# Fused cross-attention and top-1 MoE feed-forward kernel in raw Bass: hand-placed semaphores, per-engine loops, and attention SBUF reused by the routed feed-forward stage

A Trainium2 kernel in raw Bass, reviewed for correctness before it was run.

## The reference

~~~python
import numpy as np
import jax
import jax.numpy as jnp
def _softmax(x, axis=-1):
    return jax.nn.softmax(x, axis=axis)
def _gelu(x):
    return jax.nn.gelu(x, approximate=True)
def _silu(x):
    return jax.nn.silu(x)
def _sigmoid(x):
    return jax.nn.sigmoid(x)
def _layernorm(x, axis=-1, eps=1e-05):
    m = jnp.mean(x, axis=axis, keepdims=True)
    v = jnp.var(x, axis=axis, keepdims=True)
    return (x - m) / jnp.sqrt(v + eps)
def _scatter_add(tgt, idx, src, axis=0):
    return tgt.at[idx].add(src)
def _segment_sum(src, seg, n):
    return jax.ops.segment_sum(src, seg, n)
kernel_name = 'mk_xattn_ffn_d1_seqx_r4_1a9166'
def setup_inputs(seed: int=0):
    np.random.seed(seed)
    _w = jnp.asarray
    def _rec_inputs():
        import jax
        import jax.numpy as jnp
        _rk = jax.random.key(seed)
        x = -0.0002928 + 1 * jax.random.normal(jax.random.fold_in(_rk, 1), (16, 100, 256), jnp.float32)
        _lenS = 100 - jax.random.randint(jax.random.fold_in(_rk, 7), (16,), 0, max(1, 100 // 4) + 1, jnp.int32)
        _lenS2 = 361 - jax.random.randint(jax.random.fold_in(_rk, 8), (16,), 0, max(1, 361 // 4) + 1, jnp.int32)
        _ctx_768P = jax.random.normal(jax.random.fold_in(_rk, 11), (16, 16, 192), jnp.float32)
        _ctx_768c = jax.random.dirichlet(jax.random.fold_in(_rk, 511), 0.3 * jnp.ones((16,), jnp.float32), (16, 361))
        _ctx_768t = jnp.einsum('bsk,bkd->bsd', _ctx_768c, _ctx_768P)
        _ctx_768t = _ctx_768t * jax.lax.rsqrt(jnp.mean(jnp.square(_ctx_768t)) + 1e-12) * 0.953939
        ctx_768 = 2.09791e-05 + 1.00001 * (_ctx_768t + 0.3 * jax.random.normal(jax.random.fold_in(_rk, 611), (16, 361, 192), jnp.float32))
        return (x, ctx_768)
    x, ctx_768 = _rec_inputs()
    def _L0_xattn_setup():
        import jax, jax.numpy as jnp
        import numpy as np
        B, LQ, LKV = (2, 512, 512)
        C, CTX, H, DK = (256, 192, 16, 64)
        SCALE = DK ** (-0.5)
        key = jax.random.key(seed)
        kx, ky, kq, kkv, kp, kb = jax.random.split(key, 6)
        return {'x': jax.random.normal(kx, (B, LQ, C), dtype=jnp.float32), 'y': jax.random.normal(ky, (B, LKV, CTX), dtype=jnp.float32), 'Wq': jax.random.normal(kq, (C, H * DK), dtype=jnp.float32) * C ** (-0.5), 'Wkv': jax.random.normal(kkv, (CTX, 2 * H * DK), dtype=jnp.float32) * CTX ** (-0.5), 'Wproj': jax.random.normal(kp, (H * DK, C), dtype=jnp.float32) * (H * DK) ** (-0.5), 'bproj': jax.random.normal(kb, (C,), dtype=jnp.float32) * 0.01}
    _L0_xattn_all = _L0_xattn_setup()
    _L0_xattn_in = {k: v for k, v in _L0_xattn_all.items() if k in ('Wq', 'Wkv', 'Wproj', 'bproj')}
    del _L0_xattn_all
    def _L0_ffn_setup():
        import jax, jax.numpy as jnp
        import numpy as np
        B, T, C, I, E = (4, 512, 256, 704, 7)
        def _swiglu(h, w1, w2, w3):
            return jax.nn.silu(h @ w1.T) * (h @ w3.T) @ w2.T
        key = jax.random.key(seed)
        ks = jax.random.split(key, 9)
        sc_c = 1.0 / np.sqrt(C)
        sc_i = 1.0 / np.sqrt(I)
        return {'x': jax.random.normal(ks[0], (B, T, C), jnp.float32), 'router_w': jax.random.normal(ks[1], (E, C), jnp.float32) * sc_c, 'routing_bias': jnp.zeros((E,), jnp.float32), 'sw1': jax.random.normal(ks[2], (I, C), jnp.float32) * sc_c, 'sw2': jax.random.normal(ks[3], (C, I), jnp.float32) * sc_i, 'sw3': jax.random.normal(ks[4], (I, C), jnp.float32) * sc_c, 'ew1': jax.random.normal(ks[5], (E, I, C), jnp.float32) * sc_c, 'ew2': jax.random.normal(ks[6], (E, C, I), jnp.float32) * sc_i, 'ew3': jax.random.normal(ks[7], (E, I, C), jnp.float32) * sc_c}
    _L0_ffn_all = _L0_ffn_setup()
    _L0_ffn_in = {k: v for k, v in _L0_ffn_all.items() if k in ('router_w', 'routing_bias', 'sw1', 'sw2', 'sw3', 'ew1', 'ew2', 'ew3')}
    del _L0_ffn_all
    return {'x': x, 'ctx_768': ctx_768, 'L0_xattn_Wq': _L0_xattn_in['Wq'], 'L0_xattn_Wkv': _L0_xattn_in['Wkv'], 'L0_xattn_Wproj': _L0_xattn_in['Wproj'], 'L0_xattn_bproj': _L0_xattn_in['bproj'], 'L0_ffn_router_w': _L0_ffn_in['router_w'], 'L0_ffn_routing_bias': _L0_ffn_in['routing_bias'], 'L0_ffn_sw1': _L0_ffn_in['sw1'], 'L0_ffn_sw2': _L0_ffn_in['sw2'], 'L0_ffn_sw3': _L0_ffn_in['sw3'], 'L0_ffn_ew1': _L0_ffn_in['ew1'], 'L0_ffn_ew2': _L0_ffn_in['ew2'], 'L0_ffn_ew3': _L0_ffn_in['ew3']}
def reference(x, ctx_768, L0_xattn_Wq, L0_xattn_Wkv, L0_xattn_Wproj, L0_xattn_bproj, L0_ffn_router_w, L0_ffn_routing_bias, L0_ffn_sw1, L0_ffn_sw2, L0_ffn_sw3, L0_ffn_ew1, L0_ffn_ew2, L0_ffn_ew3):
    import jax
    import jax.numpy as jnp
    def _L0_xattn_ref(x, y, Wq, Wkv, Wproj, bproj):
        import jax, jax.numpy as jnp
        import numpy as np
        B, LQ, LKV = (2, 512, 512)
        C, CTX, H, DK = (256, 192, 16, 64)
        SCALE = DK ** (-0.5)
        b, lq, _ = x.shape
        lkv = y.shape[1]
        q = (x @ Wq).reshape(b, lq, H, DK).transpose(0, 2, 1, 3)
        kv = (y @ Wkv).reshape(b, lkv, 2, H, DK).transpose(2, 0, 3, 1, 4)
        k, v = (kv[0], kv[1])
        atten = jax.nn.softmax(jnp.einsum('bhid,bhjd->bhij', q, k) * SCALE, axis=-1)
        res = jnp.einsum('bhij,bhjd->bhid', atten, v)
        res = res.transpose(0, 2, 1, 3).reshape(b, lq, H * DK)
        out = res @ Wproj + bproj
        return out
    def _L0_ffn_ref(x, router_w, routing_bias, sw1, sw2, sw3, ew1, ew2, ew3):
        import jax, jax.numpy as jnp
        import numpy as np
        B, T, C, I, E = (4, 512, 256, 704, 7)
        def _swiglu(h, w1, w2, w3):
            return jax.nn.silu(h @ w1.T) * (h @ w3.T) @ w2.T
        b, t, c = x.shape
        shared_out = _swiglu(x, sw1, sw2, sw3)
        logits = jnp.clip(x @ router_w.T + routing_bias, -50.0, 50.0)
        probs = jax.nn.sigmoid(logits)
        num_switched = 1
        topk_probs, topk_idx = jax.lax.top_k(probs, num_switched)
        topk_probs = jnp.clip(topk_probs, 1e-08, 1.0 - 1e-08)
        xf = x.reshape(-1, c)
        sel = topk_idx.reshape(-1)
        p = topk_probs.reshape(-1)
        switched = jnp.zeros_like(xf)
        n_experts = ew1.shape[0]
        for e in range(n_experts):
            y = _swiglu(xf, ew1[e], ew2[e], ew3[e])
            w = jnp.where(sel == e, p, 0.0)
            switched = switched + w[:, None] * y
        switched = switched.reshape(b, t, c)
        total_weight = 0.5 + topk_probs.sum(axis=-1)
        total_weight = jnp.clip(total_weight[..., None] + 1e-08, 0.5, 2.0)
        return 0.5 / total_weight * shared_out + switched / total_weight
    x = x + _L0_xattn_ref(_layernorm(x, axis=-1), ctx_768, L0_xattn_Wq, L0_xattn_Wkv, L0_xattn_Wproj, L0_xattn_bproj)
    x = x + _L0_ffn_ref(_layernorm(x, axis=-1), L0_ffn_router_w, L0_ffn_routing_bias, L0_ffn_sw1, L0_ffn_sw2, L0_ffn_sw3, L0_ffn_ew1, L0_ffn_ew2, L0_ffn_ew3)
    return x
_drawn_inputs = setup_inputs
def setup_inputs(seed=0):
    import zlib
    import numpy as np
    out = dict(_drawn_inputs(seed))
    spreads = {'L0_ffn_routing_bias': (0.0, 0.1)}
    factors = {}
    for name, (base, spread) in spreads.items():
        noise = np.random.default_rng([zlib.crc32(name.encode()), seed]).standard_normal(out[name].shape)
        drawn = base * np.exp(spread * noise) if base else spread * noise
        out[name] = jnp.asarray(drawn.astype(out[name].dtype))
    for name, factor in factors.items():
        out[name] = (out[name] * factor).astype(out[name].dtype)
    return out
~~~

## The kernel

A first version; none has passed the check yet.

The kernel runs layer norm, 16-head cross-attention, a second layer norm, a shared SwiGLU and a top-1 routed SwiGLU in one launch, with five engine programs ordered only by semaphores. K and V projections use float32r hi/lo splits, and attention is pipelined over 128 head-pair steps. Tokens are scattered into expert-sorted 128-row tiles in a zeroed DRAM buffer, processed per tile, and scatter-added onto a stored base. Attention buffers are released before the expert weights and routing buffers are allocated, so that both phases fit in SBUF.

~~~python
from contextlib import ExitStack
import numpy as np
import concourse.bass as bass
from concourse import mybir
F32 = mybir.dt.float32
F32R = mybir.dt.float32r
U32 = mybir.dt.uint32
I32 = mybir.dt.int32
ACT = mybir.ActivationFunctionType
ALU = mybir.AluOpType
AX = mybir.AxisListType
B, LQ, C = 16, 100, 256
LKV, CTX = 361, 192
H, DK = 16, 64
HD = H * DK
PAIRS = H // 2
STEPS = B * PAIRS
PER = 2 * PAIRS
CC = C // 128
LKE = LKV + 1
KT = 121
NKT = 3
LKP = KT * NKT
LKA = LKP + 1
SCALE = float(DK) ** -0.5
EPS = 1e-5
VU = 2 * NKT
E, I = 7, 704
IC = 6
IM = 640
IR = I - IM
T = 128
NT = (B * LQ + E * (T - 1)) // T
W13 = 2 * I
WROW = CC * W13 + IC * C
XW = C + 2
CHB = 4
CHN = CHB * LQ
CHUNKS = B // CHB
NC_ = (B * LQ + T - 1) // T
SATURATED = 16.64
SKIP = 8192.0
PARTS = dict(tri=LQ, ones=LQ, desc=E, jt=NC_, before=E * E, upto=E * E, tidx=NT, ids=B)
CN = sum(PARTS.values())
def const_slice(cst, name):
    at = 0
    for k, n in PARTS.items():
        if k == name:
            return cst[:, at:at + n]
        at += n
def constants():
    q = np.arange(LQ)
    e = np.arange(E)
    row = dict(desc=E - e, jt=T * np.arange(NC_), before=T * (e[None, :] < e[:, None]).reshape(-1),
               upto=(e[None, :] <= e[:, None]).reshape(-1), tidx=np.arange(NT))
    full = {k: np.broadcast_to(v, (LQ, v.size)) for k, v in row.items()}
    full |= dict(tri=q[:, None] < q[None, :], ones=np.ones((LQ, LQ)), ids=q[:, None] + LQ * np.arange(B)[None, :] + 1)
    return np.concatenate([full[k].astype(np.float32) for k in PARTS], axis=1)
def build(nc, x, ylay, wq, wkv, wproj, bproj, eye, router, rbias, experts, consts, out):
    xs_dram = nc.dram_tensor("xs_dram", (NT * T, XW), F32, kind="Internal").ap()
    with ExitStack() as ctx:
        def sb(name, shape, dt=F32):
            return ctx.enter_context(nc.sbuf_tensor(name, shape, dt))
        def sem(name):
            return ctx.enter_context(nc.semaphore(name))
        ident = sb("ident", [128, 128])
        x_sb = sb("x_sb", [LQ, B, C])
        bp_sb = sb("bp_sb", [LQ, C])
        xnT = sb("xnT", [128, CC, B * LQ])
        w_sh = sb("w_sh", [128, WROW])
        expo = sb("expo", [LQ, B])
        stats = sb("stats", [LQ, B, 6])
        mv = sb("mv", [LQ, B, 2])
        rstd = sb("rstd", [LQ, B])
        router_sb = sb("router_sb", [128, CC, E])
        rb_sb = sb("rb_sb", [LQ, E])
        cst = sb("cst", [LQ, CN])
        attention = ctx.enter_context(ExitStack())
        def sb(name, shape, dt=F32):
            return attention.enter_context(nc.sbuf_tensor(name, shape, dt))
        wq_sb = sb("wq_sb", [128, CC, HD])
        wp_sb = sb("wp_sb", [128, PAIRS, C])
        w_raw = w_sh[:, 0:4 * HD].rearrange("p (a n) -> p a n", a=2)
        wa_hi = sb("wa_hi", [128, 2 * HD], F32R)
        wa_lo = sb("wa_lo", [128, 2 * HD], F32R)
        wb_hi = sb("wb_hi", [128, 2 * HD], F32R)
        wb_lo = sb("wb_lo", [128, 2 * HD], F32R)
        y_raw = sb("y_raw", [128, 2, 2, LKA])
        ya_hi = sb("ya_hi", [128, 2, LKA], F32R)
        ya_lo = sb("ya_lo", [128, 2, LKA], F32R)
        yb_hl = sb("yb_hl", [128, 2, LKA], F32R)
        kT = sb("kT", [128, H, LKE], F32R)
        q_hi = sb("q_hi", [128, H, LQ], F32R)
        q_lo = sb("q_lo", [128, H, LQ], F32R)
        v_sb = sb("v_sb", [KT, 2, NKT, HD])
        probs = sb("probs", [LQ, 2, 2, LKA])
        nmax = sb("nmax", [LQ, 2, 2])
        rsum = sb("rsum", [LQ, 2, 2])
        rinv = sb("rinv", [LQ, 2, 2])
        pT = sb("pT", [KT, 2, NKT, 2, LQ])
        oT = sb("oT", [128, 2, LQ])
        xn = sb("xn", [LQ, 2, C])
        zeros = sb("zeros", [128, XW])
        one = sb("one", [128, 1])
        attention.close()
        def sb(name, shape, dt=F32):
            return ctx.enter_context(nc.sbuf_tensor(name, shape, dt))
        w_ex = sb("w_ex", [128, E, WROW])
        logit = sb("logit", [LQ, B, E])
        key = sb("key", [LQ, B, E])
        onehot = sb("onehot", [LQ, B, E])
        cum = sb("cum", [LQ, 2, B, E])
        cmp = sb("cmp", [LQ, E, max(NC_, E, NT)])
        tmp = sb("tmp", [LQ, B, E])
        small = sb("small", [LQ, 12, B])
        ntile = sb("ntile", [LQ, 4, E])
        pos = sb("pos", [LQ, B], U32)
        tile_ex = sb("tile_ex", [1, NT], I32)
        tile_exf = sb("tile_exf", [1, NT])
        xr = sb("xr", [LQ, B, XW])
        hT = sb("hT", [128, IC, CHN])
        silu = sb("silu", [128, I])
        xs = sb("xs", [T, 2, XW])
        xsT = sb("xsT", [128, 2, CC, T])
        y_out = sb("y_out", [T, 2, C])
        idx_f = sb("idx_f", [T, 2, 2])
        idx = sb("idx", [T, 2], U32)
        hT_flat = hT[:].rearrange("p m q -> p (m q)")
        h_rt = hT_flat[:, 0:I]
        hT_rt = [hT_flat[:, I + IC * T * i:I + IC * T * (i + 1)].rearrange("p (m q) -> p m q", m=IC) for i in range(2)]
        ps = ctx.enter_context(nc.psum_tensor("ps", [128, 8, 512], F32))
        ps_s, ps_t = ps[:, 0:2, :], ps[:, 2:4, :]
        ps_o, ps_y, ps_kq, ps_v = (ps[:, i, :] for i in range(4, 8))
        QO = 384
        ld_id, ld_x, ld_bp, ld_wq, ld_wkv, ld_wp = (sem(f"ld_{n}") for n in ("id", "x", "bp", "wq", "wkv", "wp"))
        y_loaded = [sem("y_loaded0"), sem("y_loaded1")]
        pads_ready, w_split, y_split = sem("pads_ready"), sem("w_split"), sem("y_split")
        bias_added = sem("bias_added")
        y_step = sem("y_step")
        stat_ready, aggr_ready, rstd_ready, xn_ready = sem("stat_ready"), sem("aggr_ready"), sem("rstd_ready"), sem("xn_ready")
        xt_ready, xnT_ready = sem("xt_ready"), sem("xnT_ready")
        scores_ready, nmax_ready, exp_done, rinv_ready, p_ready = (sem(n) for n in (
            "scores_ready", "nmax_ready", "exp_done", "rinv_ready", "p_ready"))
        pT_in_psum, pT_ready, pv_ready, o_ready, proj_ready, x1_ready = (sem(n) for n in (
            "pT_in_psum", "pT_ready", "pv_ready", "o_ready", "proj_ready", "x1_ready"))
        kq_in_psum, kq_hi_ready, kq_lo_ready, v_in_psum, v_ready = (sem(n) for n in (
            "kq_in_psum", "kq_hi_ready", "kq_lo_ready", "v_in_psum", "v_ready"))
        ld_router, ld_wsh, ld_wex, zero_ready, zero_done = (sem(n) for n in ("ld_router", "ld_wsh", "ld_wex", "zero_ready", "zero_done"))
        stats1, logits_in_psum, lmax_ready, prob_ready, onehot_ready, prefix_ready, tiles_known, pos_ready = (sem(n) for n in (
            "stats1", "logits_in_psum", "lmax_ready", "prob_ready", "onehot_ready", "prefix_ready", "tiles_known", "pos_ready"))
        gu_in_psum, silu_ready, h_ready, down_ready, xacc_ready = (sem(n) for n in (
            "gu_in_psum", "silu_ready", "h_ready", "down_ready", "xacc_ready"))
        base_stored, xs_written, dve_chain = sem("base_stored"), sem("xs_written"), sem("dve_chain")
        xs_loaded, y_added = [sem("xs_loaded0"), sem("xs_loaded1")], [sem("y_added0"), sem("y_added1")]
        xsT_in_psum, xsT_ready, rgu_in_psum, rsilu_ready, rh_ready, rhT_in_psum, rhT_ready, ry_in_psum, ry_ready, idx_ready = (sem(n) for n in (
            "xsT_in_psum", "xsT_ready", "rgu_in_psum", "rsilu_ready", "rh_ready", "rhT_in_psum", "rhT_ready", "ry_in_psum", "ry_ready", "idx_ready"))
        def each_tile(eng, step):
            step(0, 0)
            with eng.Fori(0, (NT - 3) // 2) as i:
                step(i * 2 + 1, 1)
                step(i * 2 + 2, 0)
            step(NT - 2, 1)
            step(NT - 1, 0)
            step(NT, 1)
        def tile_in(t, lag=0):
            return not isinstance(t, int) or 0 <= t - lag < NT
        block = ctx.enter_context(nc.Block())
        def each_step(eng, step, lead_in=None):
            for u in range(PER):
                step(0, u)
            with eng.Fori(1, B // 2 - 1) as it:
                for u in range(PER):
                    step(it, u)
            for u in range(PER + 3):
                step(B // 2 - 1, u)
        def static(it):
            return isinstance(it, int)
        def steps_left(it, u, lag=0):
            return not static(it) or 0 <= it * PER + u - lag < STEPS
        @block.sync
        def _(sp):
            sp.dma_start(x_sb[:], x.rearrange("b q c -> q b c")).then_inc(ld_x, 16)
            sp.dma_start(ident[:], eye).then_inc(ld_id, 16)
            sp.dma_start(w_raw[:], wkv).then_inc(ld_wkv, 16)
            sp.wait_ge(pads_ready, 1)
            sp.dma_start(y_raw[:, 0, :, 0:LKV], ylay[:, 0]).then_inc(y_loaded[0], 16)
            sp.dma_start(wq_sb[:], wq.rearrange("(k p) n -> p k n", p=128)).then_inc(ld_wq, 16)
            sp.dma_start(y_raw[:, 1, :, 0:LKV], ylay[:, 1]).then_inc(y_loaded[1], 16)
            sp.dma_start(bp_sb[:], bproj.partition_broadcast(LQ)).then_inc(ld_bp, 16)
            sp.dma_start(wp_sb[:], wproj.rearrange("(g p) n -> p g n", p=128)).then_inc(ld_wp, 16)
            sp.dma_start(router_sb[:], router.rearrange("(k p) e -> p k e", p=128)).then_inc(ld_router, 16)
            sp.dma_start(rb_sb[:], rbias.partition_broadcast(LQ)).then_inc(ld_router, 16)
            sp.dma_start(cst[:], consts).then_inc(ld_router, 16)
            sp.wait_ge(zero_ready, 1)
            sp.dma_start(xs_dram.rearrange("(t p) c -> p t c", p=T), zeros[:].unsqueeze(1).broadcast_to([T, NT, XW])).then_inc(zero_done, 16)
            sp.wait_ge(w_split, 2)
            sp.dma_start(w_sh[:], experts[0]).then_inc(ld_wsh, 16)
            def load_y(b, par):
                sp.wait_ge(y_split, b - 1)
                sp.dma_start(y_raw[:, par, :, 0:LKV], ylay[:, bass.ds(b, 1)].rearrange("p a k l -> p (a k) l")).then_inc(y_loaded[par], 16)
            with sp.Fori(1, B // 2) as it:
                for par in range(2):
                    load_y(2 * it + par, par)
            sp.wait_ge(x1_ready, B)
            for e in range(E):
                sp.dma_start(w_ex[:, e, :], experts[e + 1]).then_inc(ld_wex, 16)
            def store_base(c):
                sp.wait_ge(xacc_ready, c * CHB + CHB)
                sp.dma_start(out.rearrange("b q c -> q b c")[:, bass.ds(c * CHB, CHB), :], x_sb[:, bass.ds(c * CHB, CHB), :]).then_inc(base_stored, 16)
            with sp.Fori(0, CHUNKS) as c:
                store_base(c)
            sp.wait_ge(xs_written, 16 * B)
            def load_tile(t, par):
                if tile_in(t):
                    if not isinstance(t, int) or t >= 2:
                        sp.wait_ge(ry_ready, t - 1)
                    sp.dma_start(xs[:, par, :], xs_dram[bass.ds(t * T, T), :]).then_inc(xs_loaded[par], 16)
            each_tile(sp, load_tile)
        @block.gpsimd
        def _(pool):
            pool.memset(one[:], 1.0)
            pool.memset(y_raw[:], 0.0)
            pool.memset(probs[:], 0.0).then_inc(pads_ready, 1)
            pool.memset(zeros[:], 0.0).then_inc(zero_ready, 1)
            def split_y(b, par):
                pool.wait_ge(y_loaded[par], 8 * (b - par) + 16)
                pool.tensor_tensor(ya_hi[:, par, :], y_raw[:, par, 0, :], one[:].broadcast_to([128, LKA]), ALU.mult)
                pool.tensor_tensor(yb_hl[:, par, :], y_raw[:, par, 1, :], one[:].broadcast_to([128, LKA]), ALU.mult).then_inc(y_step, 1)
                pool.wait_ge(y_step, 2 * b + 1)
                pool.tensor_tensor(ya_lo[:, par, :], y_raw[:, par, 0, :], ya_hi[:, par, :].bitcast(F32), ALU.subtract).then_inc(y_step, 1)
                pool.wait_ge(y_step, 2 * b + 2)
                pool.tensor_tensor(yb_hl[64:128, par, :], y_raw[64:128, par, 1, :], yb_hl[64:128, par, :].bitcast(F32), ALU.subtract).then_inc(y_split, 1)
                pool.wait_ge(y_split, b + 1)
            pool.wait_ge(ld_wkv, 16)
            pool.tensor_copy(wa_hi[:], w_raw[:, 0, :])
            pool.tensor_copy(wb_hi[:], w_raw[:, 1, :]).then_inc(w_split, 1)
            pool.wait_ge(aggr_ready, 2)
            pool.tensor_tensor(rstd[:], rstd[:], expo[:], ALU.pow).then_inc(rstd_ready, 1)
            pool.wait_ge(w_split, 1)
            pool.tensor_tensor(wa_lo[:], w_raw[:, 0, :], wa_hi[:].bitcast(F32), ALU.subtract)
            pool.tensor_tensor(wb_lo[:], w_raw[:, 1, :], wb_hi[:].bitcast(F32), ALU.subtract).then_inc(w_split, 1)
            split_y(0, 0)
            split_y(1, 1)
            pool.wait_ge(ld_bp, 16)
            pool.wait_ge(xn_ready, B)
            for b in range(B):
                last = pool.tensor_tensor(x_sb[:, b, :], x_sb[:, b, :], bp_sb[:], ALU.add)
            last.then_inc(bias_added, 1)
            def step(it, u):
                n, buf = it * PER + u, u % 2
                if u % PAIRS == 1 and (not static(it) or it * 2 + u // PAIRS + 2 < B):
                    b = it * 2 + u // PAIRS
                    pool.wait_ge(kq_in_psum, PAIRS * b + PAIRS)
                    split_y(b + 2, u // PAIRS)
                if steps_left(it, u):
                    pool.wait_ge(rinv_ready, n + 1)
                    pool.tensor_tensor(probs[:, buf, :, 0:LKV], probs[:, buf, :, 0:LKV], rinv[:, buf, :].unsqueeze(2).broadcast_to([LQ, 2, LKV]), ALU.mult).then_inc(p_ready, 1)
            each_step(pool, step)
            pool.wait_ge(aggr_ready, 4)
            pool.tensor_tensor(rstd[:], rstd[:], expo[:], ALU.pow).then_inc(rstd_ready, 1)
            pool.wait_ge(zero_done, 16)
            pool.wait_ge(pos_ready, 1)
            for b in range(B):
                pool.indirect_dma_start(out=xs_dram, out_offset=bass.IndirectOffsetOnAxis(ap=pos[:, b:b + 1], axis=0),
                                        in_=xr[:, b, :], in_offset=None).then_inc(xs_written, 16)
            def add_tile(t, par):
                if tile_in(t):
                    pool.wait_ge(ry_ready, t + 1)
                    pool.wait_ge(base_stored, 16 * CHUNKS)
                    pool.indirect_dma_start(out=out.rearrange("b q c -> (b q) c"), out_offset=bass.IndirectOffsetOnAxis(ap=idx[:, par:par + 1], axis=0),
                                            in_=y_out[:, par, :], in_offset=None, bounds_check=B * LQ - 1, oob_is_err=False,
                                            compute_op=ALU.add).then_inc(y_added[par], 16)
            for t in range(NT):
                add_tile(t, t % 2)
            pool.wait_ge(y_added[0], 16 * ((NT + 1) // 2))
            pool.wait_ge(y_added[1], 16 * (NT // 2))
        @block.tensor
        def _(pe):
            pe.wait_ge(ld_id, 16)
            for b in range(B):
                pe.wait_ge(xn_ready, b + 1)
                if b >= 2:
                    pe.wait_ge(xnT_ready, b - 1)
                for k in range(CC):
                    last = pe.transpose(ps_t[:, b % 2, k * LQ:(k + 1) * LQ], xn[:, b % 2, k * 128:(k + 1) * 128], ident[:LQ, :LQ])
                last.then_inc(xt_ready, 1)
            def project_kq(b, g, par):
                cols = slice(g * 128, (g + 1) * 128)
                parts = ((wa_lo, ya_hi), (wa_hi, ya_lo), (wb_lo, yb_hl), (wb_hi, yb_hl), (wa_hi, ya_hi))
                for i, (w, y) in enumerate(parts):
                    pe.matmul(ps_kq[:, 0:LKE], w[:, cols], y[:, par, 0:LKE], start=i == 0, stop=i == 4)
                for k in range(CC):
                    last = pe.matmul(ps_kq[:, QO:QO + LQ], wq_sb[:, k, cols], xnT[:, k, bass.ds(b * LQ, LQ)], start=k == 0, stop=k == CC - 1)
                last.then_inc(kq_in_psum, 1)
            def project_v(i, par):
                j, half = i % NKT, i // NKT
                rows, cols = slice(j * KT, (j + 1) * KT), slice(HD + 512 * half, HD + 512 * half + 512)
                parts = ((ya_lo, wa_hi), (ya_hi, wa_lo), (yb_hl, wb_lo), (yb_hl, wb_hi), (ya_hi, wa_hi))
                for m, (y, w) in enumerate(parts):
                    last = pe.matmul(ps_v[:KT, :], y[:, par, rows], w[:, cols], start=m == 0, stop=m == 4)
                last.then_inc(v_in_psum, 1)
            pe.wait_ge(w_split, 2)
            pe.wait_ge(y_split, 1)
            pe.wait_ge(ld_wq, 16)
            pe.wait_ge(xnT_ready, B)
            for g in range(PAIRS):
                if g:
                    pe.wait_ge(kq_lo_ready, g)
                project_kq(0, g, 0)
                if g < VU:
                    if g:
                        pe.wait_ge(v_ready, g)
                    project_v(g, 0)
            def step(it, u):
                n, buf, g = it * PER + u, u % 2, u % PAIRS
                b, par = it * 2 + u // PAIRS, (u // PAIRS) % 2
                more = not static(it) or b + 1 < B
                if steps_left(it, u):
                    if static(it) and n:
                        pe.wait_ge(exp_done, n)
                    elif not static(it):
                        pe.wait_ge(exp_done, n)
                    if not more or (static(it) and it == 0 and u == 0):
                        pe.wait_ge(kq_lo_ready, n + 1)
                    for h in range(2):
                        for m, qq in enumerate((q_lo, q_hi)):
                            last = pe.matmul(ps_s[:LQ, h, 0:LKE], qq[:, 2 * g + h, :], kT[:, 2 * g + h, :], start=m == 0, stop=m == 1)
                    last.then_inc(scores_ready, 1)
                if steps_left(it, u, 2):
                    gv, pv = (u - 2) % PAIRS, ((u - 2) // PAIRS) % 2
                    pe.wait_ge(pT_ready, n - 1)
                    if not (static(it) and n < 3):
                        pe.wait_ge(o_ready, n - 2)
                    if static(it) and n == 2:
                        pe.wait_ge(v_ready, VU)
                    elif gv == 0:
                        pe.wait_ge(v_ready, VU * (it * 2 + u // PAIRS) + VU)
                    for j in range(NKT):
                        last = pe.matmul(ps_o[:, 0:2 * LQ], v_sb[:, pv, j, gv * 128:(gv + 1) * 128], pT[:, buf, j, :, :], start=j == 0, stop=j == NKT - 1)
                    last.then_inc(pv_ready, 1)
                if more and steps_left(it, u):
                    if g == 0:
                        pe.wait_ge(y_split, b + 2)
                    pe.wait_ge(kq_lo_ready, n + PAIRS)
                    project_kq(b + 1, g, 1 - par)
                if steps_left(it, u, 1):
                    pe.wait_ge(p_ready, n)
                    if static(it) and n == 1:
                        pass
                    elif not steps_left(it, u, 2):
                        pe.wait_ge(pT_ready, n - 1)
                    for h in range(2):
                        for j in range(NKT):
                            last = pe.transpose(ps_t[:KT, h, j * LQ:(j + 1) * LQ], probs[:, 1 - buf, h, j * KT:(j + 1) * KT], ident[:LQ, :LQ])
                    last.then_inc(pT_in_psum, 1)
                if more and 1 <= g < 1 + VU:
                    pe.wait_ge(v_ready, VU * (b + 1) + g - 1)
                    project_v(g - 1, 1 - par)
                if steps_left(it, u, 3):
                    go = (u - 3) % PAIRS
                    pe.wait_ge(o_ready, n - 2)
                    if static(it) and n == 3:
                        pe.wait_ge(ld_wp, 16)
                    elif go == 0:
                        pe.wait_ge(x1_ready, it * 2 + (u - 3) // PAIRS)
                    last = pe.matmul(ps_y[:LQ, 0:C], oT[:, 1 - buf, :], wp_sb[:, go, :], start=go == 0, stop=go == PAIRS - 1)
                    if go == PAIRS - 1:
                        last.then_inc(proj_ready, 1)
            each_step(pe, step)
            for b in range(B):
                pe.wait_ge(xn_ready, B + b + 1)
                if b >= 2:
                    pe.wait_ge(xnT_ready, B + b - 1)
                for k in range(CC):
                    last = pe.transpose(ps_t[:, b % 2, k * LQ:(k + 1) * LQ], xr[:, b, k * 128:(k + 1) * 128], ident[:LQ, :LQ])
                last.then_inc(xt_ready, 1)
            pe.wait_ge(ld_router, 48)
            for b in range(B):
                pe.wait_ge(xnT_ready, B + b + 1)
                for k in range(CC):
                    last = pe.matmul(ps[:LQ, 6, b * 8:b * 8 + E], xnT[:, k, b * LQ:(b + 1) * LQ], router_sb[:, k, :], start=k == 0, stop=k == CC - 1)
            last.then_inc(logits_in_psum, 1)
            pe.wait_ge(ld_wsh, 16)
            def shared_up(c, m):
                i = c * IC + m
                if not isinstance(i, int) or i >= 2:
                    pe.wait_ge(h_ready, i - 1)
                bank = 2 * (m % 2)
                for side in range(1 if m == IC - 1 else 2):
                    lo = 2 * IM if m == IC - 1 else side * IM + m * 128
                    for k in range(CC):
                        last = pe.matmul(ps[:, bank + side, 0:CHN], w_sh[:, k * W13 + lo:k * W13 + lo + 128],
                                         xnT[:, k, bass.ds(c * CHN, CHN)], start=k == 0, stop=k == CC - 1)
                last.then_inc(gu_in_psum, 1)
            def shared_down(c, first):
                pe.wait_ge(h_ready, c * IC + IC)
                for j in range(CHB):
                    if not (first and j < 2):
                        pe.wait_ge(xacc_ready, c * CHB + j - 1)
                    for m in range(IC):
                        rows = 128 if m < IC - 1 else IR
                        last = pe.matmul(ps[:LQ, 4 + j % 2, 0:C], hT[:rows, m, j * LQ:(j + 1) * LQ],
                                         w_sh[:rows, CC * W13 + m * C:CC * W13 + (m + 1) * C], start=m == 0, stop=m == IC - 1)
                    last.then_inc(down_ready, 1)
            shared_up(0, 0)
            pe.wait_ge(onehot_ready, 1)
            pe.matmul(ps[:LQ, 7, 0:B * E], const_slice(cst, "tri"), onehot[:].rearrange("p b e -> p (b e)"), start=True, stop=True)
            pe.matmul(ps[:LQ, 7, 128:128 + B * E], const_slice(cst, "ones"), onehot[:].rearrange("p b e -> p (b e)"), start=True, stop=True).then_inc(prefix_ready, 1)
            for m in range(1, IC):
                shared_up(0, m)
            shared_down(0, True)
            with pe.Fori(1, CHUNKS) as c:
                for m in range(IC):
                    shared_up(c, m)
                shared_down(c, False)
            pe.wait_ge(ld_wex, 16 * E)
            pe.wait_ge(xacc_ready, B)
            def transpose_tile(t, par):
                pe.wait_ge(xs_loaded[par], 8 * (t - par) + 16)
                for k in range(CC):
                    last = pe.transpose(ps[:, 6, k * T:(k + 1) * T], xs[:, par, k * 128:(k + 1) * 128], ident[:])
                last.then_inc(xsT_in_psum, 1)
            def expert_of(t):
                return pe.value_load(tile_ex[0:1, bass.ds(t, 1)], min_val=0, max_val=E - 1)
            def routed(t, par):
                if tile_in(t):
                    e = expert_of(t)
                    if not isinstance(t, int) or t > 0:
                        pe.wait_ge(rh_ready, t)
                    pe.wait_ge(xsT_ready, t + 1)
                    for lo, n in ((0, 512), (512, 128), (IM, 384), (IM + 384, 256), (2 * IM, 128)):
                        for k in range(CC):
                            last = pe.matmul(ps[:, lo // 512, lo % 512:lo % 512 + n], xsT[:, par, k, :],
                                             w_ex[:, bass.ds(e, 1), k * W13 + lo:k * W13 + lo + n].rearrange("p o n -> p (o n)"), start=k == 0, stop=k == CC - 1)
                    last.then_inc(rgu_in_psum, 1)
                if tile_in(t, 1):
                    e = expert_of(t - 1)
                    pe.wait_ge(rhT_ready, t)
                    if not isinstance(t, int) or t > 1:
                        pe.wait_ge(ry_ready, t - 1)
                    for m in range(IC):
                        rows = 128 if m < IC - 1 else IR
                        last = pe.matmul(ps[:, 5, 0:C], hT_rt[1 - par][:rows, m, :],
                                         w_ex[:rows, bass.ds(e, 1), CC * W13 + m * C:CC * W13 + (m + 1) * C].rearrange("p o n -> p (o n)"), start=m == 0, stop=m == IC - 1)
                    last.then_inc(ry_in_psum, 1)
                if tile_in(t, -1):
                    transpose_tile(t + 1, 1 - par)
                if tile_in(t):
                    pe.wait_ge(rh_ready, t + 1)
                    for m in range(IC):
                        cols = 128 if m < IC - 1 else IR
                        last = pe.transpose(ps[:cols, 3 + m // 4, (m % 4) * T:(m % 4 + 1) * T], h_rt[:, m * 128:m * 128 + cols], ident[:])
                    last.then_inc(rhT_in_psum, 1)
            transpose_tile(0, 0)
            pe.wait_ge(tiles_known, 1)
            each_tile(pe, routed)
        @block.scalar
        def _(act):
            for b in range(B):
                act.wait_ge(xt_ready, b + 1)
                act.activation(xnT[:, :, b * LQ:(b + 1) * LQ], ps_t[:, b % 2, 0:CC * LQ].rearrange("p (k q) -> p k q", k=CC), ACT.Copy).then_inc(xnT_ready, 1)
            def kq_hi(n1, g):
                act.wait_ge(kq_in_psum, n1)
                for h in range(2):
                    act.activation(kT[0:64, 2 * g + h, :], ps_kq[64 * h:64 * h + 64, 0:LKE], ACT.Copy)
                for h in range(2):
                    for half in range(2):
                        last = act.activation(q_hi[64 * half:64 * half + 64, 2 * g + h, :], ps_kq[64 * h:64 * h + 64, QO:QO + LQ], ACT.Copy, scale=SCALE)
                last.then_inc(kq_hi_ready, 1)
            def v_copy(n1, i, par):
                act.wait_ge(v_in_psum, n1)
                act.activation(v_sb[:, par, i % NKT, 512 * (i // NKT):512 * (i // NKT) + 512], ps_v[:KT, :], ACT.Copy).then_inc(v_ready, 1)
            for g in range(PAIRS):
                kq_hi(g + 1, g)
                if g < VU:
                    v_copy(g + 1, g, 0)
            def step(it, u):
                n, buf, g = it * PER + u, u % 2, u % PAIRS
                b, par = it * 2 + u // PAIRS, (u // PAIRS) % 2
                more = not static(it) or b + 1 < B
                if steps_left(it, u):
                    act.wait_ge(nmax_ready, n + 1)
                    for h in range(2):
                        last = act.activation(probs[:, buf, h, 0:LKV], ps_s[:LQ, h, 0:LKV], ACT.Exp, bias=nmax[:, buf, h:h + 1], scale=1.0, accum_out=rsum[:, buf, h:h + 1])
                    last.then_inc(exp_done, 1)
                if steps_left(it, u, 2):
                    act.wait_ge(pv_ready, n - 1)
                    for h in range(2):
                        last = act.activation(oT[64 * h:64 * h + 64, buf, :], ps_o[64 * h:64 * h + 64, h * LQ:(h + 1) * LQ], ACT.Copy)
                    last.then_inc(o_ready, 1)
                if more and steps_left(it, u):
                    kq_hi(n + PAIRS + 1, g)
                if more and 1 <= g < 1 + VU:
                    v_copy(VU * (b + 1) + g, g - 1, 1 - par)
            each_step(act, step)
            for b in range(B):
                act.wait_ge(xt_ready, B + b + 1)
                act.activation(xnT[:, :, b * LQ:(b + 1) * LQ], ps_t[:, b % 2, 0:CC * LQ].rearrange("p (k q) -> p k q", k=CC), ACT.Copy).then_inc(xnT_ready, 1)
            act.wait_ge(lmax_ready, 1)
            act.activation(small[:, 1, :], small[:, 0, :], ACT.Exp, scale=-1.0).then_inc(prob_ready, 1)
            def shared_silu(c, m):
                i = c * IC + m
                act.wait_ge(gu_in_psum, i + 1)
                if not isinstance(i, int) or i >= 1:
                    act.wait_ge(h_ready, i)
                rows = 128 if m < IC - 1 else IR
                act.activation(silu[:rows, 0:CHN], ps[:rows, 2 * (m % 2), 0:CHN], ACT.Silu).then_inc(silu_ready, 1)
            for m in range(IC):
                shared_silu(0, m)
            with act.Fori(1, CHUNKS) as c:
                for m in range(IC):
                    shared_silu(c, m)
            ps_flat = ps[:].rearrange("p k n -> p (k n)")
            def routed(t, par):
                if tile_in(t, 1):
                    act.wait_ge(rhT_in_psum, t)
                    hT_ps = ps_flat[:, 3 * 512:3 * 512 + IC * T].rearrange("p (m q) -> p m q", m=IC)
                    act.activation(hT_rt[1 - par][:, 0:IC - 1, :], hT_ps[:, 0:IC - 1, :], ACT.Copy)
                    act.activation(hT_rt[1 - par][:IR, IC - 1, :], hT_ps[:IR, IC - 1, :], ACT.Copy).then_inc(rhT_ready, 1)
                if tile_in(t):
                    act.wait_ge(rgu_in_psum, t + 1)
                    if not isinstance(t, int) or t > 0:
                        act.wait_ge(rh_ready, t)
                    act.activation(silu[:, 0:IM], ps_flat[:, 0:IM], ACT.Silu)
                    act.activation(silu[:, IM:I], ps_flat[:, 2 * IM:2 * IM + IR], ACT.Silu).then_inc(rsilu_ready, 1)
            each_tile(act, routed)
        @block.vector
        def _(dve):
            dve.memset(expo[:], -0.5)
            dve.wait_ge(ld_x, 16)
            for b in range(B):
                last = dve.bn_stats(stats[:, b, :], x_sb[:, b, :])
            last.then_inc(stat_ready, 1)
            dve.wait_ge(stat_ready, 1)
            for b in range(B):
                last = dve.bn_aggr(mv[:, b, :], stats[:, b, :])
            last.then_inc(aggr_ready, 1)
            dve.wait_ge(aggr_ready, 1)
            dve.tensor_scalar(rstd[:], mv[:, :, 1], EPS, None, ALU.add).then_inc(aggr_ready, 1)
            dve.wait_ge(rstd_ready, 1)
            for b in range(B):
                if b >= 2:
                    dve.wait_ge(xt_ready, b - 1)
                dve.tensor_scalar(xn[:, b % 2, :], x_sb[:, b, :], mv[:, b, 0:1], rstd[:, b:b + 1], ALU.subtract, ALU.mult).then_inc(xn_ready, 1)
            def kq_lo(n1, g):
                dve.wait_ge(kq_hi_ready, n1)
                for h in range(2):
                    dve.tensor_tensor(kT[64:128, 2 * g + h, :], ps_kq[64 * h:64 * h + 64, 0:LKE], kT[0:64, 2 * g + h, :].bitcast(F32), ALU.subtract)
                for h in range(2):
                    for half in range(2):
                        rows = slice(64 * half, 64 * half + 64)
                        last = dve.scalar_tensor_tensor(q_lo[rows, 2 * g + h, :], ps_kq[64 * h:64 * h + 64, QO:QO + LQ], SCALE, q_hi[rows, 2 * g + h, :].bitcast(F32), ALU.mult, ALU.subtract)
                last.then_inc(kq_lo_ready, 1)
            for g in range(PAIRS):
                kq_lo(g + 1, g)
            dve.wait_ge(pads_ready, 1)
            def step(it, u):
                n, buf, g = it * PER + u, u % 2, u % PAIRS
                b = it * 2 + u // PAIRS
                more = not static(it) or b + 1 < B
                if steps_left(it, u):
                    dve.wait_ge(scores_ready, n + 1)
                    dve.tensor_reduce(nmax[:, buf, :], ps_s[:LQ, :, 0:LKV], AX.X, ALU.max, negate=True).then_inc(nmax_ready, 1)
                    dve.wait_ge(exp_done, n + 1)
                    dve.reciprocal(rinv[:, buf, :], rsum[:, buf, :]).then_inc(rinv_ready, 1)
                if steps_left(it, u, 1):
                    dve.wait_ge(pT_in_psum, n)
                    dve.tensor_copy(pT[:, 1 - buf, :, :, :].rearrange("p j h q -> p h j q"), ps_t[:KT, :, 0:NKT * LQ].rearrange("p h (j q) -> p h j q", j=NKT)).then_inc(pT_ready, 1)
                if more and steps_left(it, u):
                    kq_lo(n + PAIRS + 1, g)
                if steps_left(it, u, 3) and (u - 3) % PAIRS == PAIRS - 1:
                    bo = it * 2 + (u - 3) // PAIRS
                    dve.wait_ge(proj_ready, bo + 1)
                    if static(it) and it == 0 and u == PAIRS + 2:
                        dve.wait_ge(bias_added, 1)
                    dve.tensor_tensor(x_sb[:, bass.ds(bo, 1), :].rearrange("p o c -> p (o c)"), x_sb[:, bass.ds(bo, 1), :].rearrange("p o c -> p (o c)"), ps_y[:LQ, 0:C], ALU.add).then_inc(x1_ready, 1)
                    dve.wait_ge(x1_ready, bo + 1)
                    dve.bn_stats(stats[:, bass.ds(bo, 1), :].rearrange("p o s -> p (o s)"), x_sb[:, bass.ds(bo, 1), :].rearrange("p o c -> p (o c)")).then_inc(stats1, 1)
            each_step(dve, step)
            def link(ins):
                chain[0] += 1
                ins.then_inc(dve_chain, 1)
                dve.wait_ge(dve_chain, chain[0])
            chain = [0]
            dve.wait_ge(stats1, B)
            for b in range(B):
                last = dve.bn_aggr(mv[:, b, :], stats[:, b, :])
            last.then_inc(aggr_ready, 1)
            dve.wait_ge(aggr_ready, 3)
            dve.tensor_scalar(rstd[:], mv[:, :, 1], EPS, None, ALU.add).then_inc(aggr_ready, 1)
            dve.wait_ge(rstd_ready, 2)
            for b in range(B):
                dve.tensor_scalar(xr[:, b, 0:C], x_sb[:, b, :], mv[:, b, 0:1], rstd[:, b:b + 1], ALU.subtract, ALU.mult).then_inc(xn_ready, 1)
            def over_e(v):
                return v.unsqueeze(2).broadcast_to([LQ, B, E])
            def over_b(v):
                return v.unsqueeze(1).broadcast_to([LQ, B, E])
            lmax, ex, kmax, dmax, prob, tw, cs, pos_f = (small[:, i, :] for i in range(8))
            desc = const_slice(cst, "desc")
            dve.wait_ge(logits_in_psum, 1)
            link(dve.tensor_tensor(logit[:], ps[:LQ, 6, 0:B * 8].rearrange("p (b e) -> p b e", b=B)[:, :, 0:E], over_b(rb_sb[:]), ALU.add))
            link(dve.tensor_scalar(logit[:], logit[:], 50.0, -50.0, ALU.min, ALU.max))
            dve.tensor_reduce(lmax, logit[:], AX.X, ALU.max).then_inc(lmax_ready, 1)
            dve.wait_ge(lmax_ready, 1)
            dve.tensor_scalar(key[:], logit[:], SATURATED, None, ALU.min)
            link(dve.tensor_scalar(kmax, lmax, SATURATED, None, ALU.min))
            link(dve.tensor_tensor(tmp[:], key[:], over_e(kmax), ALU.is_equal))
            link(dve.tensor_tensor(tmp[:], tmp[:], over_b(desc), ALU.mult))
            link(dve.tensor_reduce(dmax, tmp[:], AX.X, ALU.max))
            dve.tensor_tensor(onehot[:], over_b(desc), over_e(dmax), ALU.is_equal).then_inc(onehot_ready, 1)
            dve.wait_ge(prob_ready, 1)
            link(dve.tensor_scalar(ex, ex, 1.0, None, ALU.add))
            link(dve.reciprocal(prob, ex))
            link(dve.tensor_scalar(prob, prob, 1e-8, 1.0, ALU.max, ALU.min))
            link(dve.tensor_scalar(tw, prob, 0.5, 1e-8, ALU.add, ALU.add))
            link(dve.tensor_scalar(tw, tw, 0.5, 2.0, ALU.max, ALU.min))
            link(dve.reciprocal(tw, tw))
            link(dve.tensor_scalar(cs, tw, 0.5, None, ALU.mult))
            link(dve.tensor_tensor(xr[:, :, C], prob, tw, ALU.mult))
            link(dve.tensor_copy(xr[:, :, C + 1], const_slice(cst, "ids")))
            dve.wait_ge(prefix_ready, 1)
            before = ps[:LQ, 7, 0:B * E].rearrange("p (b e) -> p b e", b=B)
            count = ps[:LQ, 7, 128:128 + B * E].rearrange("p (b e) -> p b e", b=B)
            link(dve.tensor_copy(cum[:, 0], count))
            side, s = 0, 1
            while s < B:
                dve.tensor_copy(cum[:, 1 - side, 0:s, :], cum[:, side, 0:s, :])
                link(dve.tensor_tensor(cum[:, 1 - side, s:B, :], cum[:, side, s:B, :], cum[:, side, 0:B - s, :], ALU.add))
                side, s = 1 - side, 2 * s
            upto, ranks = cum[:, side], cum[:, 1 - side]
            tiles, start_row, end_tile = (ntile[:, i, :] for i in range(3))
            link(dve.tensor_tensor(cmp[:, :, 0:NC_], upto[:, B - 1, :].unsqueeze(2).broadcast_to([LQ, E, NC_]),
                                   const_slice(cst, "jt").unsqueeze(1).broadcast_to([LQ, E, NC_]), ALU.is_gt))
            link(dve.tensor_reduce(tiles, cmp[:, :, 0:NC_], AX.X, ALU.add))
            for name, to in (("before", start_row), ("upto", end_tile)):
                link(dve.tensor_tensor(cmp[:, :, 0:E], const_slice(cst, name).rearrange("p (a b) -> p a b", a=E),
                                       tiles.unsqueeze(1).broadcast_to([LQ, E, E]), ALU.mult))
                link(dve.tensor_reduce(to, cmp[:, :, 0:E], AX.X, ALU.add))
            over = cmp[:].rearrange("p a b -> p (a b)")[0:1, 0:NT * E].rearrange("p (t e) -> p t e", t=NT)
            link(dve.tensor_tensor(over, end_tile[0:1].unsqueeze(1).broadcast_to([1, NT, E]),
                                   const_slice(cst, "tidx")[0:1].unsqueeze(2).broadcast_to([1, NT, E]), ALU.is_le))
            link(dve.tensor_reduce(tile_exf[:], over, AX.X, ALU.add))
            dve.tensor_scalar(tile_ex[:], tile_exf[:], float(E - 1), None, ALU.min).then_inc(tiles_known, 1)
            link(dve.tensor_tensor(ranks, upto, before, ALU.add))
            link(dve.tensor_tensor(ranks, ranks, count, ALU.subtract))
            link(dve.tensor_tensor(ranks, ranks, over_b(start_row), ALU.add))
            link(dve.tensor_tensor(ranks, ranks, onehot[:], ALU.mult))
            link(dve.tensor_reduce(pos_f, ranks, AX.X, ALU.add))
            dve.tensor_copy(pos[:], pos_f).then_inc(pos_ready, 1)
            def shared_h(c, m):
                dve.wait_ge(silu_ready, c * IC + m + 1)
                if m < IC - 1:
                    dve.tensor_tensor(hT[:, m, :], silu[:, 0:CHN], ps[:, 2 * (m % 2) + 1, 0:CHN], ALU.mult).then_inc(h_ready, 1)
                else:
                    dve.tensor_tensor(hT[:IR, m, :], silu[:IR, 0:CHN], ps[IR:128, 2 * (m % 2), 0:CHN], ALU.mult).then_inc(h_ready, 1)
            def shared_acc(c):
                for j in range(CHB):
                    b = c * CHB + j
                    dve.wait_ge(down_ready, b + 1)
                    x_b = x_sb[:, bass.ds(b, 1), :].rearrange("p o c -> p (o c)")
                    dve.scalar_tensor_tensor(x_b, ps[:LQ, 4 + j % 2, 0:C], cs[:, bass.ds(b, 1)], x_b, ALU.mult, ALU.add).then_inc(xacc_ready, 1)
            with dve.Fori(0, CHUNKS) as c:
                for m in range(IC):
                    shared_h(c, m)
                shared_acc(c)
            ps_flat = ps[:].rearrange("p k n -> p (k n)")
            def tile_in_T(t, par):
                dve.wait_ge(xsT_in_psum, t + 1)
                dve.tensor_copy(xsT[:, par, :, :], ps[:, 6, 0:CC * T].rearrange("p (k q) -> p k q", k=CC)).then_inc(xsT_ready, 1)
            def routed(t, par):
                if tile_in(t, 1):
                    o = 1 - par
                    dve.wait_ge(ry_in_psum, t)
                    if not isinstance(t, int) or t > 2:
                        dve.wait_ge(y_added[o], 8 * (t - 1 - o))
                    dve.tensor_scalar(idx_f[:, o, 0:1], xs[:, o, C + 1:C + 2], 0.0, SKIP, ALU.is_equal, ALU.mult)
                    dve.tensor_scalar(y_out[:, o, :], ps[:, 5, 0:C], xs[:, o, C:C + 1], None, ALU.mult).then_inc(idx_ready, 1)
                    dve.wait_ge(idx_ready, t)
                    dve.scalar_tensor_tensor(idx[:, o:o + 1], xs[:, o, C + 1:C + 2], -1.0, idx_f[:, o, 0:1], ALU.add, ALU.add).then_inc(ry_ready, 1)
                if tile_in(t, -1):
                    tile_in_T(t + 1, 1 - par)
                if tile_in(t):
                    dve.wait_ge(rsilu_ready, t + 1)
                    dve.tensor_tensor(h_rt[:, 0:IM], silu[:, 0:IM], ps_flat[:, IM:2 * IM], ALU.mult)
                    dve.tensor_tensor(h_rt[:, IM:I], silu[:, IM:I], ps_flat[:, 2 * IM + IR:W13], ALU.mult).then_inc(rh_ready, 1)
            tile_in_T(0, 0)
            each_tile(dve, routed)
def lay_expert(w1, w2, w3):
    up = np.concatenate([w1[:IM], w3[:IM], w1[IM:], w3[IM:]]).T
    down = np.zeros((IC * 128, C), w2.dtype)
    down[:I] = w2.T
    return np.concatenate([up.reshape(CC, 128, W13).transpose(1, 0, 2).reshape(128, -1),
                           down.reshape(IC, 128, C).transpose(1, 0, 2).reshape(128, -1)], axis=1)
def kernel(**inputs):
    import numpy as _np
    import concourse.bacc as _bacc
    from concourse import mybir as _mybir
    from concourse.bass_utils import run_bass_kernel_spmd as _run
    nc = _bacc.Bacc("TRN2", target_bir_lowering=False, num_devices=1)
    a = {k: _np.asarray(v) for k, v in inputs.items()}
    yT = a["ctx_768"].transpose(2, 0, 1)
    wkv = a["L0_xattn_Wkv"]
    arrays = {
        "x": a["x"],
        "ylay": _np.stack([yT[:128], _np.concatenate([yT[128:], yT[128:]])], axis=2),
        "wq": a["L0_xattn_Wq"],
        "wkv": _np.stack([wkv[:128], _np.concatenate([wkv[128:], wkv[128:]])], axis=1),
        "wproj": a["L0_xattn_Wproj"], "bproj": a["L0_xattn_bproj"],
        "eye": _np.eye(128, dtype=_np.float32),
        "router": a["L0_ffn_router_w"].T, "rbias": a["L0_ffn_routing_bias"],
        "experts": _np.stack([lay_expert(*(a[f"L0_ffn_sw{i}"] for i in (1, 2, 3)))]
                             + [lay_expert(*(a[f"L0_ffn_ew{i}"][e] for i in (1, 2, 3))) for e in range(E)]),
        "consts": constants(),
    }
    arrays = {k: _np.ascontiguousarray(v) for k, v in arrays.items()}
    args = [nc.dram_tensor(k, v.shape, _mybir.dt.from_np(v.dtype), kind="ExternalInput").ap() for k, v in arrays.items()]
    out = nc.dram_tensor("out", (B, LQ, C), F32, kind="ExternalOutput").ap()
    build(nc, *args, out)
    r = _run(nc, [arrays], core_ids=[0])
    return r.results[0]["out"]
~~~

## The check

The check is the build for the chip, then a run in the instruction-level simulator with its race detector on. The run must end, and the outputs must be finite and agree with the reference within bounds. The ways it can end:

A. it passes
B. a data race: two accesses to the same memory (SBUF, PSUM or DRAM) that nothing orders, a PSUM bank conflict among them
C. a semaphore race: a wait that different increments can meet, or an increment or clear that is not ordered with a wait and can change what the wait sees
D. deadlock or hang: instructions wait on each other for ever, whether the build finds the cycle, the simulator stops, or the run times out
E. NaN or inf turns up in an output or on the way
F. wrong values: finite, but they differ from the reference by more than the check allows
G. a read of memory that was never written or still holds another tile's data, or an access out of bounds
H. the build refuses the kernel: no space, an operand or instruction that the hardware rules do not allow, or a check of the builder such as low-precision accumulation
I. the chip stops the program with an error

## The review, before the run

**Space.** Persistent tensors take about 50.3 KB per partition, attention about 138.8 KB and the feed-forward set about 161.4 KB. The larger phase totals about 211.7 KB against about 208 KiB usable, as the Trainium skill's SBUF page gives it. It fits with about 1.2 KB spare, so nearly every attention byte is reused after `attention.close()`. Each attention tensor therefore needs its last access ordered before the new owner's first write.

**Reuse, tensor by tensor.**
- `w_ex` covers `wq_sb` through most of `v_sb`. SP waits `x1_ready, B`, which follows the last projection. That comes after every PE read, every pool split and every ACT copy. Safe.
- `logit`, `cum`, `cmp` and `small` cover the tail of `v_sb` and part of `probs`. DVE reaches them after `proj_ready`. Safe.
- `xr` starts about 126,200 bytes into the region and spans 16 rows of 1,032 bytes. It covers part of `probs`, and `nmax`, `rsum`, `rinv`, `pT`, `oT`, `xn`, `zeros` and `one`.
- All of those except `zeros` have a compute reader that PE, and then DVE, has transitively waited for.
- `zeros` lies at about 137,800–138,800, under `xr[:, 11]` and `xr[:, 12]`. Its reader is a DMA: `sp.dma_start(xs_dram..., zeros[:]...).then_inc(zero_done, 16)`.

**The least trusted place.** The only wait on `zero_done` is on pool, after pool has issued the second `ALU.pow` with `.then_inc(rstd_ready, 1)`. DVE waits `rstd_ready, 2` and immediately writes `xr[:, b, 0:C]`.

That edge leaves pool before pool has seen `zero_done`. No other engine waits for `zero_done`, and SP never does. So the DMA read of `zeros` and the DVE write of `xr` rows 11 and 12 have no path between them. In time the fill finishes long before, so values would be right.

Later SP loads are observed, but the Trainium skill's DMA page says completion on one issuing engine is not FIFO, so they prove nothing about this one. A detector that treats the SP queue as ordered would accept it. One that needs the completion semaphore reports it.

**Attention counts.** These were traced for n = 0, 1, 2, 3, the loop body, and 128–130.
- `kq_in_psum` n+9 meets `kq_lo_ready` n+8.
- `v_ready` runs 6(b+1)+g−1, and `pT_ready` n−1 and `o_ready` n−2 match their producers.
- `kT` is single-buffered, but the next batch's pair g is projected after `scores(n)` in PE order.
- `split_y(b+2)` waits `kq_in_psum` 8b+8, which follows the last `project_v` of batch b.
- `y_loaded` reaches 16 per load per parity, matching `8*(b-par)+16`.

**PSUM.** The eight banks have separate roles. ACT and DVE reads of bank 6 are serialised by `kq_hi_ready`, and PE rewrites it only after `kq_lo_ready`. Several `start=True` groups share banks 6, 7, 1 and 2, but each group is complete before the next start. No collision was found.

**Routed stage.** NT = 19 and `each_tile` covers 0, 1–16, 17, 18 and drain step 19 with matching parities. The `y_added` wait of 8(t−1−o), `xs_loaded`, `rh_ready` and `rhT_ready` all agree. No wait cycle appears. The scatter-adds overlap in time but name distinct rows, and padding rows get index 8191 and are skipped.

**Same-engine reads after writes.** Each is waited for, for instance through `link`, `y_step`, `idx_ready`, `stat_ready` or a transitive path. `one` is ordered through `pads_ready`, SP and `y_loaded`.

**Uninitialised data.** Pads of `y_raw` and `probs` are zeroed, `xs_dram` is filled, and `hT` chunk 5 is read only on 64 rows.

**Numerics.** `SCALE` is exact, and tie handling takes the first index. Expert layout, slot positions and the 0.5/total weighting match the reference.

**Build.** Unusual but plausible items are pool `pow`, an odd 121-column float32r stationary operand, and `value_load` at a register offset.

Chances: A 0.25, B 0.60, C 0.02, D 0.02, E 0.01, F 0.03, G 0.02, H 0.04, I 0.01.

Forecast: B

## The result

The version passed the check.

## Why

The pass comes with the race detector on. No earlier try and no run with a part left out is shown, so the grounds below come from the code.

**`zeros` under `xr`.** By the declared sizes, taken one after another, `zeros` lies under `xr[:, 11]` and `xr[:, 12]`. The fill is a DMA read of `zeros`, and its own semaphore is waited for only after pool's second `rstd_ready` increment. A second path exists.
- SP issues the fill before the loop that calls `load_y`, on the same queue.
- Pool waits for each of those loads: `pool.wait_ge(y_loaded[par], 8 * (b - par) + 16)`. For b = 14 and 15 that is 128, which is all eight loads of that parity.
- Only after those waits, in pool's program order, comes the second `ALU.pow` with `.then_inc(rstd_ready, 1)`.
- DVE waits `rstd_ready, 2` before it writes `xr`.

The fill and the `load_y` DMAs both have 128 partitions as their slowest dimension, so both use all 16 engines. The Trainium skill's DMA page says each engine's semaphore increment lands only after its earlier writes. It also says a later completion in a queue shows that earlier descriptors have finished reading. A full `y_loaded` therefore puts the fill behind it. Issuing the fill from another queue, or after the `load_y` loop, would have cut this path.

**`xs_dram`.** The fill and the scatter write the same rows. `pool.wait_ge(zero_done, 16)` stands before the scatters. Without it the direct guard is gone, and the order of the zeros before the tokens would rest on implicit paths such as that of `y_loaded`.

**`y_out` and its scatter-add.** Before DVE rewrites a slot it waits `y_added[o]` at 8(t−1−o). That is 16 for every earlier tile of that parity, and the tile about to be written has not yet been issued. With one semaphore for both parities, the other slot's increments could fill the count.

**`h_rt`, single-buffered.** DVE writes tile t after `rsilu_ready`. ACT raises that only after `act.wait_ge(rhT_in_psum, t)`, so PE has already transposed tile t−1. Two other orders cover the same reuse: ACT's silu waits `rgu_in_psum` t+1, which PE raises after those transposes in its own order, and DVE waits `ry_in_psum` t earlier in the same step.

**`kT`, single-buffered.** In PE order the scores of pair g precede `project_kq(b + 1, g, 1 - par)`. ACT overwrites `kT` only after `kq_in_psum`.

**Base and padding.** `pool.wait_ge(base_stored, 16 * CHUNKS)` asks for all four stores. Padding rows give −1 + 8192 = 8191, above the bound 1599, and are skipped.

**Not settled.** The addresses actually given are not shown. Nor is it shown whether the detector accepted the `zeros` reuse by queue order or by another rule.

## On a chip

The `zeros` reuse rests on the DMA page's ordering rule and on both transfers using the same 16 engines; the engine split was worked out from the code and not run on a chip. How closely the simulator's float32r rounding and pool `pow` match the silicon is not shown by anything above.

## The review in hindsight

The forecast was B and the version passed. The layout arithmetic was right, and so was the remark that pool raises `rstd_ready` before it waits for `zero_done`.

The step that went wrong is: "Later SP loads are observed, but the Trainium skill's DMA page says completion on one issuing engine is not FIFO, so they prove nothing about this one." It took the non-FIFO statement as general without checking its condition. The page's example is a later transfer on one engine beside an earlier one on 16. Here the fill and every `load_y` span 128 partitions, so each engine used by the fill also posts an increment for the load. The hazard was also an earlier read against a later write, and the page treats finished reads as guaranteed by a later completion in the same queue.

Two lines would have shown the path before any run: pool's wait on `y_loaded` inside `split_y`, and its place before the second `rstd_ready` increment. The review did say that a detector which treats the SP queue as ordered would accept the code, but it gave the larger chance to the other reading. Its semaphore counts and PSUM roles are consistent with the pass.

## What to carry to other kernels

When a buffer read by a DMA is reused, look beyond that DMA's own semaphore: a later DMA on the same queue whose full completion is waited for can also order the reuse. Check that both transfers use the same engines, from the slowest dimension of each access pattern, and whether the earlier transfer reads or writes the reused bytes. Such an order is implicit, so moving either DMA to another queue or changing its outer dimension can remove it; a direct wait on the first DMA's semaphore before the reuse does not depend on that.
